# A change to a kernel

A Trainium2 kernel in raw Bass. Each change is traced through the code before it is run; then its result is given, and at the end why.

## The inputs

From the reference program:

~~~python
kernel_name = 'mk_prb_d1_jaxref_r8_66ae17'
_drawn_inputs = setup_inputs
def setup_inputs(seed: int=0):
    np.random.seed(seed)
    _w = jnp.asarray
    def _L0_attn_setup():
        import jax, jax.numpy as jnp
        import numpy as np
        HIDDEN = 256
        HEADS = 16
        HEAD_DIM = HIDDEN // HEADS
        NEG = -10000000000.0
        key = jax.random.key(seed)
        k1, k2, k3 = jax.random.split(key, 3)
        x = jax.random.normal(k1, (2, 256, HIDDEN), dtype=jnp.float32)
        w_qkv = jax.random.normal(k2, (HIDDEN, 3 * HIDDEN), dtype=jnp.float32) / np.sqrt(HIDDEN)
        w_out = jax.random.normal(k3, (HIDDEN, HIDDEN), dtype=jnp.float32) / np.sqrt(HIDDEN)
        return {'x': x, 'w_qkv': w_qkv, 'w_out': w_out}
    _L0_attn_in = _L0_attn_setup()
    def _L0_ffn_setup():
        import jax, jax.numpy as jnp
        import numpy as np
        BF16 = jnp.bfloat16
        E4M3 = jnp.float8_e4m3fn
        FEATURES = 256
        HIDDEN = 1024
        B, S = (4, 256)
        def _qdot(x, w, out_dtype=BF16):
            return jnp.dot(x.astype(E4M3), w.astype(E4M3), preferred_element_type=out_dtype)
        key = jax.random.key(seed)
        k1, k2, k3 = jax.random.split(key, 3)
        x = jax.random.normal(k1, (B, S, FEATURES), dtype=BF16)
        w_gating = jax.random.normal(k2, (2, FEATURES, HIDDEN), dtype=jnp.float32) / np.sqrt(FEATURES)
        w_linear = jax.random.normal(k3, (HIDDEN, FEATURES), dtype=jnp.float32) / np.sqrt(HIDDEN)
        return {'x': x, 'w_gating': w_gating, 'w_linear': w_linear}
    _L0_ffn_in = _L0_ffn_setup()
    _d = {'L0_attn_x': _L0_attn_in['x'], 'L0_attn_w_qkv': _L0_attn_in['w_qkv'], 'L0_attn_w_out': _L0_attn_in['w_out'], 'L0_ffn_w_gating': _L0_ffn_in['w_gating'], 'L0_ffn_w_linear': _L0_ffn_in['w_linear']}
    _x0 = _d['L0_attn_x']
    _d['L0_attn_x'] = jax.random.normal(jax.random.fold_in(jax.random.key(seed), 1), (16, 256, 256), dtype=_x0.dtype)
    del _x0
    return _d
def setup_inputs(seed=0):
    import zlib
    import numpy as np
    out = dict(_drawn_inputs(seed))
    spreads = {}
    factors = {}
    for name, (base, spread) in spreads.items():
        noise = np.random.default_rng([zlib.crc32(name.encode()), seed]).standard_normal(out[name].shape)
        drawn = base * np.exp(spread * noise) if base else spread * noise
        out[name] = jnp.asarray(drawn.astype(out[name].dtype))
    for name, factor in factors.items():
        out[name] = (out[name] * factor).astype(out[name].dtype)
    return out
~~~

## The kernel

This version passes the check below. Parts that the changes do not touch are left out, as marked.

~~~python
from contextlib import ExitStack
import concourse.bass as bass
from concourse import mybir
F32 = mybir.dt.float32
F32R = mybir.dt.float32r
BF16 = mybir.dt.bfloat16
FP8 = mybir.dt.float8e4
ALU = mybir.AluOpType
ACT = mybir.ActivationFunctionType
AXIS_X = mybir.AxisListType.X
P = 128
EPS = 1e-5
MASKED = -1e30
def attention_ffn(nc, x, w_qkv, w_out, w_gating, w_linear, out):
    B, S, D = x.shape
    H = 16
    DH = D // H
    HID = w_linear.shape[0]
    KD = D // P
    TILES = B * S // P
    CT = 4
    C = CT * P
    CHUNKS = TILES // CT
# ... lines 24 to 30 stand in the diff
    ROW = P // 2 - 1
    WARM_UP = 30
    Q_SCALE = DH ** -0.5
    QLO, QHI, KHI, KLO = range(4)
    x_tiles = x.rearrange("b (t p) d -> p (b t) d", p=P)
    out_tiles = out.rearrange("b (t p) d -> b p t d", p=P)
    xt_store = nc.dram_tensor("xt_store", (B, P, 2 * KD, S), F32, kind="Internal").ap()
    ctx = ExitStack()
    with ctx:
        def sb(name, shape, dt):
            return ctx.enter_context(nc.sbuf_tensor(name, shape, dt))
        def sem(name):
            return ctx.enter_context(nc.semaphore(name))
        xres = sb("xres", [P, TILES, D], F32)
        stack = [sb(f"stack{i}", [P, PAIRS, 2, S], F32R) for i in range(NB)]
        arena = sb("arena", [P, UNITS, 2, 512], F32)
        wg_raw = arena[:, :, :, :].rearrange("p n e b -> p (n e b)")[:, 0:2 * KD * HID].rearrange("p (g k n) -> p g k n", g=2, k=KD)
        wl_raw = arena[:, :, :, :].rearrange("p n e b -> p (n e b)")[:, 2 * KD * HID:2 * KD * HID + J * D].rearrange("p (j n) -> p j n", j=J)
        w_raw = sb("w_raw", [P, KD, 4 * D], F32)
        wq_part = sb("wq_part", [P, 2, KD, 4 * D], F32R)
        wg8 = sb("wg8", [P, 2, KD, HID], FP8)
        wl8 = sb("wl8", [P, J, D], FP8)
        xn = sb("xn", [P, CT, D], F32)
# ... lines 54 to 57 left out
        ffn = sb("ffn", [P, 2, 2, D], BF16)
        stats = sb("stats", [P, CT, 6], F32)
        mean_var = sb("mean_var", [P, CT, 2], F32)
        var_eps = sb("var_eps", [P, CT], F32)
        rstd = sb("rstd", [P, CT], F32)
        minus_half = sb("minus_half", [P, CT], F32)
        ident = sb("ident", [P, P], F32)
        zeros = sb("zeros", [2 * DH, S], F32)
        causal = sb("causal", [P, QT, P], BF16)
        masked = sb("masked", [P, 3, 512], BF16)
        xs = [sb(f"xs{i}", [P, 2, KD, S], F32R) for i in range(2)]
# ... lines 69 to 79 stand in the diff
        max_ps, exp_ps, pv_ps, misc = ps[:, 0:3, :], ps[:, 3:5, :], ps[:, 5, :], ps[:, 6:8, :]
        down_ps = [misc[:, 0, :], misc[:, 1, :]]
        x0_in = [sem(f"x0_in{i}") for i in range(2)]
        x_in = [sem(f"x_in{i}") for i in range(CHUNKS - 1)]
        wg_in = [sem(f"wg_in{i}") for i in range(2)]
        wl_in, wq_in = sem("wl_in"), sem("wq_in")
        wg_cast = [sem(f"wg_cast{i}") for i in range(2)]
        wl_cast, wq_scaled, wq_hi_done, wq_split = sem("wl_cast"), sem("wq_scaled"), sem("wq_hi_done"), sem("wq_split")
        const_step, consts = sem("const_step"), sem("consts")
        stats_step, stats_done, eps_added, rstd_done, xn_done = sem("stats_step"), sem("stats_done"), sem("eps_added"), sem("rstd_done"), sem("xn_done")
        xt_ready, xt_hi, x8_done, xt_lo, xt_stored = sem("xt_ready"), sem("xt_hi"), sem("x8_done"), sem("xt_lo"), sem("xt_stored")
        gate_ready, up_ready, gelu_done, act_done = sem("gate_ready"), sem("up_ready"), sem("gelu_done"), sem("act_done")
        down_ready, ffn_done, residual_done = sem("down_ready"), sem("ffn_done"), sem("residual_done")
        xs_in = [sem(f"xs_in{i}") for i in range(2)]
        qk_ready = [sem(f"qk_ready{i}") for i in range(2)]
        qk_hi = [sem(f"qk_hi{i}") for i in range(2)]
        qk_lo = [sem(f"qk_lo{i}") for i in range(2)]
        v_ones, stack_zero, stack_ones = sem("v_ones"), sem("stack_zero"), sem("stack_ones")
# ... lines 98 to 109 stand in the diff
            for c in range(CHUNKS):
                step(c, c < CHUNKS - 1, c < CHUNKS - 2)
                if c >= CHUNKS - 3 and c < CHUNKS - 1:
                    project(c - CHUNKS + 3)
        def at(c, n):
            return isinstance(c, int) and c == n
        def by_head(w, which):
            return w.rearrange("p (g j u d) -> p g u d j", g=2, u=2, d=DH) if which < 2 else w
        def by_row(w, which):
            return w.rearrange("p (g u d j) -> p g u d j", g=2, u=2, d=DH) if which < 2 else w
        def settled(eng):
            eng.nop(nofuse=True)
        def has(b):
            return 0 <= b < B
        @block.sync
        def _(sp):
            def load_x(c, n, done):
                sp.dma_start(xres[:, c * CT:(c + n) * CT, :], x_tiles[:, c * CT:(c + n) * CT, :]).then_inc(done, 16)
            for i in range(2):
                half = slice(i * CT // 2, (i + 1) * CT // 2)
                sp.dma_start(xres[:, half, :], x_tiles[:, half, :]).then_inc(x0_in[i], 16)
# ... lines 131 to 137 left out
            sp.dma_start(wl_raw, w_linear.rearrange("(j p) n -> p j n", p=P)).then_inc(wl_in, 16)
# ... lines 139 to 148 left out
            sp.dma_start(w_raw[:, :, 3 * D:4 * D], w_out.rearrange("(k p) n -> p k n", p=P)).then_inc(wq_in, 16)
            load_x(4, 1, x_in[3])
            for c in range(1, CHUNKS - 3):
# ... lines 152 to 154 left out
                if c == 1:
                    sp.wait_ge(v_ones, 4)
                sp.dma_start(stack[c - 1][3:P:4, :, :, :].rearrange("p j a s -> p (j a) s").bitcast(F32),
                             zeros[:, :].unsqueeze(1).broadcast_to([2 * DH, 2 * PAIRS, S])).then_inc(stack_zero, 16)
            sp.wait_ge(stack_zero, 16 * NB)
# ... lines 160 to 163 left out
            def load_xs(b):
                if b >= 2:
                    sp.wait_ge(v_ready, b - 1)
                if b == 2:
                    sp.wait_ge(xt_stored, 16 * (B - 4))
                if b == 3:
                    sp.wait_ge(xt_stored, 16 * B)
                sp.dma_start(xs[b % 2][:, :, :, :].rearrange("p a k s -> p (a k) s").bitcast(F32),
                             xt_store[b]).then_inc(xs_in[b % 2], 16)
            def fill_stack(b, g):
                sp.wait_ge(qk_lo[g], b + 1)
                if b >= NB:
                    sp.wait_ge(exp_ready, UNITS * (b - NB) + 3 * (g + 1))
                half = slice(4 * g, 4 * g + 4)
# ... lines 178 to 186 stand in the diff
            sp.wait_ge(xt_stored, 16 * (B - 6))
            load_xs(0)
            load_xs(1)
            store_xt(CHUNKS - 3)
            for g in range(2):
                fill_stack(0, g)
            store_xt(CHUNKS - 2)
            load_xs(2)
            sp.wait_ge(stack_ones, 16 * NB)
# ... lines 196 to 212 stand in the diff
        def _(pool):
            chain = [0]
            def link(ins):
                chain[0] += 1
                ins.then_inc(const_step, 1)
                pool.wait_ge(const_step, chain[0])
            nc.gpsimd.memset(minus_half[:], -0.5)
            nc.gpsimd.memset(ident[:], 0.0)
            link(nc.gpsimd.memset(causal[:], 0.0))
            link(nc.gpsimd.affine_select(ident[:], ident[:], pattern=[[1, P]], compare_op=ALU.not_equal, fill=1.0,
                                         base=0, channel_multiplier=-1))
            nc.gpsimd.affine_select(causal[:, 1, :], causal[:, 1, :], pattern=[[-1, P]], compare_op=ALU.is_ge,
                                    fill=MASKED, base=0, channel_multiplier=1).then_inc(consts, 1)
            def find_rstd(c):
                pool.wait_ge(stats_done, c + 1)
                settled(pool)
                nc.gpsimd.tensor_scalar(var_eps[:], mean_var[:, :, 1], EPS, None, ALU.add).then_inc(eps_added, 1)
# ... lines 230 to 233 left out
            def step(c, has_next, has_stats):
                if has_stats:
                    find_rstd(c + 2)
                for i in range(2):
                    pool.wait_ge(ffn_done, 2 * c + i + 1)
                    t = c * CT + 2 * i
                    nc.gpsimd.tensor_tensor(xres[:, bass.ds(t, 2), :], xres[:, bass.ds(t, 2), :], ffn[:, i],
                                            ALU.add).then_inc(residual_done, 1)
                if at(c, 1):
                    pool.wait_ge(wq_in, 32)
# ... lines 244 to 259 stand in the diff
                return xres[:, bass.ds(c * CT + i, 1), :].rearrange("p a d -> p (a d)")
            def find_stats(c, i):
                if at(c, 0) and i % 2 == 0:
                    dve.wait_ge(x0_in[i // 2], 16)
                elif i == 0:
# ... lines 265 to 268 left out
            def aggregate(c):
                dve.wait_ge(stats_step, c + 1)
                settled(dve)
                for i in range(CT):
                    last = nc.vector.bn_aggr(mean_var[:, i, :], stats[:, i, :])
                last.then_inc(stats_done, 1)
            def normalize(c, i):
                if i == 0:
                    dve.wait_ge(rstd_done, c + 1)
                    if not at(c, 0):
                        dve.wait_ge(xt_ready, KD * c)
# ... lines 280 to 283 left out
            def split_xt(c):
                for k in range(KD):
                    dve.wait_ge(xt_hi, KD * c + k + 1)
                    nc.vector.tensor_tensor(xt_part[:, 1, k, :], xt_ps[k][:], xt_part[:, 0, k, :].bitcast(F32),
                                            ALU.subtract).then_inc(xt_lo, 1)
# ... lines 289 to 304 left out
            def split_wq(i):
                cols = slice(i * D, (i + 1) * D)
                dve.wait_ge(wq_hi_done, i + 1)
                for k in range(KD):
                    last = nc.vector.tensor_tensor(by_row(wq_part[:, 1, k, cols], i), by_head(w_raw[:, k, cols], i),
                                                   by_row(wq_part[:, 0, k, cols].bitcast(F32), i), ALU.subtract)
                last.then_inc(wq_split, 1)
            def step(c, has_next, has_stats):
                for j in range(J):
# ... lines 314 to 316 left out
                    nc.vector.tensor_tensor(act8[:, j, :], up_ps[j % 2][:], gate[:, j % 2, :], ALU.mult, saturate=False).then_inc(act_done, 1)
# ... lines 318 to 322 left out
                    for i in range(CT):
                        find_stats(c + 2, i)
                if has_next:
                    split_xt(c + 1)
                if has_stats:
# ... lines 328 to 402 stand in the diff
                for k in range(KD):
                    act.wait_ge(xt_ready, KD * c + k + 1)
                    settled(act)
                    nc.scalar.copy(x8[:, k, :], xt_ps[k][:], saturate=False).then_inc(x8_done, 1)
                if c >= 1:
                    act.wait_ge(xt_stored, 16 * (C // S) * c)
                for k in range(KD):
                    nc.scalar.copy(xt_part[:, 0, k, :], xt_ps[k][:]).then_inc(xt_hi, 1)
            evacuate_xt(0)
            def step(c, has_next, has_stats):
                for j in range(J):
# ... lines 414 to 417 left out
                    if at(c, 0) and j == 1:
                        half = slice(HID // 2, HID)
                        act.wait_ge(wg_in[1], 16)
                        nc.scalar.copy(wg8[:, 0, :, half], wg_raw[:, 0, :, half], saturate=False).then_inc(wg_cast[1], 1)
                    if at(c, 0) and j >= J // 2:
                        rows = slice(2 * j - J, 2 * j - J + 2)
                        act.wait_ge(wl_in, 16)
                        nc.scalar.copy(wl8[:, rows, :], wl_raw[:, rows, :], saturate=False).then_inc(wl_cast, 1)
                    if 2 <= c <= 5 and j == 4:
                        if c == 2:
                            act.wait_ge(wq_scaled, 1)
                        cols = slice((c - 2) * D, (c - 1) * D)
                        for k in range(KD):
                            last = nc.scalar.copy(by_row(wq_part[:, 0, k, cols], c - 2), by_head(w_raw[:, k, cols], c - 2))
                        last.then_inc(wq_hi_done, 1)
                if has_next:
                    evacuate_xt(c + 1)
                for i in range(2):
                    act.wait_ge(down_ready, 2 * c + i + 1)
# ... lines 437 to 447 stand in the diff
                    act.wait_ge(v_ones, 3)
# ... lines 449 to 496 stand in the diff
                pe.wait_ge(xn_done, c + 1)
                for k in range(KD):
                    if c >= 1:
                        pe.wait_ge(xt_lo, KD * (c - 1) + k + 1)
                    for i in range(CT):
                        last = nc.tensor.transpose(xt_ps[k][:, i * P:(i + 1) * P], xn[:, i, k * P:(k + 1) * P], ident[:])
                    last.then_inc(xt_ready, 1)
            pe.wait_ge(consts, 1)
            def keep_warm(n):
                for i in range(n):
                    nc.tensor.transpose(gate_ps[1][:, 0:P], ident[:], ident[:])
# ... lines 508 to 511 left out
            def step(c, has_next, has_stats):
                started = c >= 1
                pe.wait_ge(x8_done, KD * (c + 1))
                for j in range(J):
# ... lines 516 to 520 left out
                    for k in range(KD):
                        last = nc.tensor.matmul(gate_ps[j % 2][:], wg8[:, 0, k, j * P:(j + 1) * P], x8[:, k, :],
                                                start=(k == 0), stop=(k == KD - 1))
                    last.then_inc(gate_ready, 1)
# ... lines 525 to 527 left out
                    for k in range(KD):
                        last = nc.tensor.matmul(up_ps[j % 2][:], wg8[:, 1, k, j * P:(j + 1) * P], x8[:, k, :],
                                                start=(k == 0), stop=(k == KD - 1))
                    last.then_inc(up_ready, 1)
                if has_next:
                    transpose_x(c + 1)
                if not started:
# ... lines 535 to 541 stand in the diff
                    for t in range(2):
                        for j in range(J):
                            tok = (2 * i + t) * P
                            if i == t == 0 and j in (0, J - 1):
                                pe.wait_ge(act_done, J * c + (J - 1 if j == 0 else J))
                                settled(pe)
                            last = nc.tensor.matmul(down_ps[i][:, t * D:(t + 1) * D], act8[:, j, tok:tok + P], wl8[:, j, :],
                                                    start=(j == 0), stop=(j == J - 1))
                    last.then_inc(down_ready, 1)
            TERMS = [(a, z, kt) for a, z in ((0, 0), (0, 1), (1, 0)) for kt in range(KD)]
            def project_qk(b, u):
                if u == 0:
                    pe.wait_ge(xs_in[b % 2], 16 * (b // 2 + 1))
# ... lines 555 to 561 stand in the diff
                for t in range(QT):
                    for i, (a, z, kt) in enumerate(TERMS):
                        last = nc.tensor.matmul(misc[:, 0, t * D:(t + 1) * D], xs[b % 2][:, z, kt, t * P:(t + 1) * P],
                                                wq_part[:, a, kt, 2 * D:3 * D], start=(i == 0), stop=(i == len(TERMS) - 1))
                last.then_inc(v_ready, 1)
# ... lines 567 to 578 stand in the diff
                st = stack[b % NB]
                if n % 3 == 0:
                    pe.wait_ge(stacked[n // 3], 48 * (b + 1))
                if 2 * unit - 1 >= 1:
                    pe.wait_ge(max_done, 2 * unit - 1)
                heads, qt = (4, 0) if n % 3 == 0 else (2, 1)
                width = 512 // heads
                j0 = n // 3 * 4 + (n % 3 - 1) * 2 if qt else n // 3 * 4
                for i in range(heads):
                    for u in range(2):
                        rows = slice(64 * u, 64 * u + ROW)
                        last = nc.tensor.matmul(max_ps[:, (2 * unit + u) % 3, i * width:(i + 1) * width],
                                                st[rows, j0 + i, 0, qt * P:(qt + 1) * P], st[rows, j0 + i, 1, 0:width],
                                                start=True, stop=True)
                last.then_inc(max_ready, 1)
# ... lines 594 to 601 stand in the diff
                width = 512 // heads
                j0 = n // 3 * 4 if kt else n // 3 * 4 + (n % 3 - 1) * 2
                for i in range(heads):
                    for u in range(2):
                        rows = slice(64 * u, 64 * u + ROW + 1)
                        last = nc.tensor.matmul(exp_ps[:, u, i * width:(i + 1) * width],
# ... lines 608 to 715 stand in the diff
    import numpy as _np
    import concourse.bacc as _bacc
    from concourse import mybir as _mybir
    from concourse.bass_utils import run_bass_kernel_spmd as _run
# ... lines 720 to 732 left out
~~~

## The check

Each version is built for the chip and then run in the instruction-level simulator with its race detector on. The run must end, and the outputs must be finite and agree with the reference within bounds. A version can fail by a data race, a semaphore race, a deadlock, NaN or inf, wrong values, a read of memory that it has not written, or a refusal by the build. The simulator fills memory that was never written with NaN and refuses most reads of bytes that still belong to an earlier tile.

## Change 1, to the kernel above

~~~diff
--- before.py
+++ after.py
@@ -24,7 +24,6 @@
     J = HID // P
     QT = S // P
     HG = 4
-    G = H // HG
     PAIRS = H // 2
     UNITS = 6
     NB = 4
@@ -69,11 +68,13 @@
         qk_part = sb("qk_part", [P, 2, 4, S], F32R)
         v_aug = [sb(f"v_aug{i}", [P, QT, H, 2 * DH], F32) for i in range(3)]
         row_max = sb("row_max", [P, 2, QT, H], F32)
-        neg_max = sb("neg_max", [H, S], F32R)
-        o_raw = w_raw[:, 1, :].rearrange("p (g s) -> p g s", g=G)
+        neg_max = [sb(f"neg_max{i}", [PAIRS, S], F32R) for i in range(2)]
+        qk_raw = w_raw[:, 1, :].rearrange("p (g a s) -> p g a s", g=2, a=2)
         y = [w_raw[:, 0, i * QT * D:(i + 1) * QT * D].rearrange("p (t d) -> p t d", t=QT) for i in range(2)]
-        r_den = sb("r_den", [P, QT, H], F32)
-        o_norm = xn[:, 0:QT, :]
+        r_den = sb("r_den", [P, H], F32)
+        o_by_q = xn[:, 0:2, :].rearrange("p t s -> p (t s)")
+        ot_raw = xn[:, 2:4, :]
+        o_norm = sb("o_norm", [P, S], F32)
         ot_part = xt_part[:, :, :, 0:S]
         ps = ctx.enter_context(nc.psum_tensor("ps", [P, 8, 512], F32))
         gate_ps, up_ps, xt_ps = [ps[:, i, :] for i in (0, 1)], [ps[:, i, :] for i in (2, 3)], [ps[:, i, :] for i in (4, 5)]
@@ -98,12 +99,16 @@
         v_ready, v_done = sem("v_ready"), sem("v_done")
         stacked = [sem(f"stacked{i}") for i in range(2)]
         max_ready, max_done = sem("max_ready"), sem("max_done")
-        maxt_ready, neg_done, neg_in = sem("maxt_ready"), sem("neg_done"), sem("neg_in")
-        exp_ready, exp_done, p_masked = sem("exp_ready"), sem("exp_done"), sem("p_masked")
-        pv_ready, o_raw_done = sem("pv_ready"), sem("o_raw_done")
-        o_ready, den_done, o_norm_done = sem("o_ready"), sem("den_done"), sem("o_norm_done")
-        ot_ready, ot_hi, ot_lo = sem("ot_ready"), sem("ot_hi"), sem("ot_lo")
-        y_ready, y_done = sem("y_ready"), sem("y_done")
+        qk_copied = [sem(f"qk_copied{i}") for i in range(2)]
+        maxt_ready = [sem(f"maxt_ready{i}") for i in range(2)]
+        neg_done = [sem(f"neg_done{i}") for i in range(2)]
+        neg_in = [sem(f"neg_in{i}") for i in range(2)]
+        exp_ready, exp_done = sem("exp_ready"), sem("exp_done")
+        p_masked = [sem(f"p_masked{i}") for i in range(2)]
+        pv_ready, o_by_q_done = sem("pv_ready"), sem("o_by_q_done")
+        den_done, o_norm_done = sem("den_done"), sem("o_norm_done")
+        ot_ready, ot_hi, ot_lo, ot_used = sem("ot_ready"), sem("ot_hi"), sem("ot_lo"), sem("ot_used")
+        y_copied, y_done = sem("y_copied"), sem("y_done")
         y_stored = [sem(f"y_stored{i}") for i in range(2)]
         block = ctx.enter_context(nc.Block())
         def ffn_steps(step, project):
@@ -178,9 +183,10 @@
                 for slot, parts in enumerate((slice(QHI, KLO), slice(QHI, KLO + 1, 2), slice(QLO, KLO, 2))):
                     sp.dma_start(stack[b % NB][slot:P:4, half, :, :].bitcast(F32),
                                  qk_part[:, g, parts, :].bitcast(F32)).then_inc(stacked[g], 16)
-            def place_max(b):
-                sp.wait_ge(neg_done, b + 1)
-                sp.dma_start(stack[b % NB][ROW:P:64, :, 0, :].bitcast(F32), neg_max[:, :].bitcast(F32)).then_inc(neg_in, 16)
+            def place_max(b, c):
+                sp.wait_ge(neg_done[c], b + 1)
+                sp.dma_start(stack[b % NB][ROW:P:64, 4 * c:4 * c + 4, 0, :].bitcast(F32),
+                             neg_max[c][:, :].bitcast(F32)).then_inc(neg_in[c], 16)
             def store_y(b):
                 sp.wait_ge(y_done, b + 1)
                 sp.dma_start(out_tiles[b], y[b % 2][:, :, :]).then_inc(y_stored[b % 2], 16)
@@ -196,17 +202,19 @@
             for g in range(2):
                 fill_stack(1, g)
             store_xt(CHUNKS - 1)
-            for s in range(B + 4):
-                if has(s - 1):
-                    place_max(s - 1)
+            for s in range(B + 5):
+                if s >= 2 and has(s):
+                    fill_stack(s, 1)
+                if has(s - 1):
+                    place_max(s - 1, 1)
                 if s >= 1 and has(s + 1):
-                    fill_stack(s + 1, 1)
-                if has(s - 3):
-                    store_y(s - 3)
-                if has(s + 2):
-                    fill_stack(s + 2, 0)
+                    fill_stack(s + 1, 0)
                 if has(s + 3):
                     load_xs(s + 3)
+                if has(s - 4):
+                    store_y(s - 4)
+                if has(s):
+                    place_max(s, 0)
             for i in range(2):
                 sp.wait_ge(y_stored[i], 16 * (B // 2))
         @block.gpsimd
@@ -244,16 +252,48 @@
                     nc.gpsimd.tensor_scalar(w_raw[:, :, 0:D], w_raw[:, :, 0:D], Q_SCALE, None, ALU.mult).then_inc(wq_scaled, 1)
             nc.gpsimd.memset(zeros[:, :], 0.0).then_inc(v_ones, 1)
             nc.gpsimd.memset(v_aug[2][:, :, :, :], 1.0).then_inc(v_ones, 1)
-            ffn_steps(step, lambda b: None)
+            def split_qk(b, g):
+                pool.wait_ge(qk_hi[g], b + 1)
+                nc.gpsimd.tensor_tensor(qk_part[:, g, QLO:KLO + 1:3, :], qk_raw[:, g, :, :], qk_part[:, g, QHI:KLO, :].bitcast(F32),
+                                        ALU.subtract).then_inc(qk_lo[g], 1)
+            def first_batches(b):
+                for g in range(2):
+                    split_qk(b, g)
+            ffn_steps(step, first_batches)
             def mask(b, n):
                 pool.wait_ge(exp_done, UNITS * b + n + 1)
                 width = P if n % 3 == 0 else 2 * P
                 diag = arena[:, n, :, :].rearrange("p e (h q) -> p (e h) q", q=width)[:, :, 0:P]
                 nc.gpsimd.affine_select(diag, diag, pattern=[[0, 1024 // width], [1, P]], compare_op=ALU.is_ge, fill=0.0,
-                                        base=0, channel_multiplier=-1).then_inc(p_masked, 1)
-            for b in range(B):
-                for n in range(UNITS):
-                    mask(b, n)
+                                        base=0, channel_multiplier=-1).then_inc(p_masked[n // 3], 1)
+            def split_ot(b, c):
+                pool.wait_ge(ot_hi, 2 * b + c + 1)
+                nc.gpsimd.tensor_tensor(ot_part[:, 1, c, :], ot_raw[:, c, :], ot_part[:, 0, c, :].bitcast(F32),
+                                        ALU.subtract).then_inc(ot_lo, 1)
+            def add_x(b):
+                pool.wait_ge(y_copied, b + 1)
+                nc.gpsimd.tensor_tensor(y[b % 2][:, :, :], y[b % 2][:, :, :], xres[:, b * QT:(b + 1) * QT, :], ALU.add).then_inc(y_done, 1)
+            for s in range(B + 5):
+                if has(s - 2):
+                    mask(s - 2, 5)
+                if has(s - 3):
+                    split_ot(s - 3, 1)
+                if s >= 1 and has(s + 1):
+                    split_qk(s + 1, 0)
+                if has(s - 1):
+                    mask(s - 1, 1)
+                    mask(s - 1, 2)
+                if has(s - 4):
+                    add_x(s - 4)
+                if s >= 1 and has(s + 1):
+                    split_qk(s + 1, 1)
+                if has(s - 1):
+                    mask(s - 1, 3)
+                    mask(s - 1, 4)
+                if has(s - 2):
+                    split_ot(s - 2, 0)
+                if has(s):
+                    mask(s, 0)
         @block.vector
         def _(dve):
             def tile(c, i):
@@ -328,75 +368,59 @@
                     aggregate(c + 2)
                 if 2 <= c <= 5:
                     split_wq(c - 2)
-            def split_qk(b, u):
-                dve.wait_ge(qk_hi[u], b + 1)
-                nc.vector.tensor_tensor(qk_part[:, u, QLO:KLO + 1:3, :], misc[:, 1 - u, :].rearrange("p (a s) -> p a s", a=2),
-                                        qk_part[:, u, QHI:KLO, :].bitcast(F32), ALU.subtract).then_inc(qk_lo[u], 1)
-            def first_batches(b):
-                for g in range(2):
-                    split_qk(b, g)
-            ffn_steps(step, first_batches)
+            ffn_steps(step, lambda b: None)
             def find_max(b, n):
                 dve.wait_ge(max_ready, UNITS * b + n + 1)
+                if n == 0 and b >= 2:
+                    dve.wait_ge(maxt_ready[1], b - 1)
                 heads, qt = (4, 0) if n % 3 == 0 else (2, 1)
                 width = 512 // heads
                 j0 = n // 3 * 4 + (n % 3 - 1) * 2 if qt else n // 3 * 4
                 for u in range(2):
                     place = (2 * (UNITS * b + n) + u) % 3
                     for i in range(heads):
-                        col = PAIRS * u + j0 + i
+                        col = PAIRS * (n // 3) + 4 * u + j0 % 4 + i
                         last = nc.vector.tensor_tensor_reduce(
                             masked[:, place, i * width:(i + 1) * width], max_ps[:, place, i * width:(i + 1) * width],
                             causal[:, 1 - qt:2, :].rearrange("p a k -> p (a k)"), 1.0, -3e38,
                             ALU.add, ALU.max, row_max[:, b % 2, qt, col:col + 1])
                     last.then_inc(max_done, 1)
-            def negate_max(b):
-                dve.wait_ge(maxt_ready, b + 1)
+            def o_to_rows(b, c):
+                dve.wait_ge(pv_ready, 2 * b + c + 1)
+                nc.vector.transpose(o_by_q, pv_ps).then_inc(o_by_q_done, 1)
+            def normalize_o(b, c):
+                done = 2 * b + c + 1
+                o = o_by_q.rearrange("p (k e) -> p k e", e=2 * DH)
+                dve.wait_ge(o_by_q_done, done)
+                nc.vector.reciprocal(r_den[:, :], o[:, :, DH]).then_inc(den_done, 1)
+                dve.wait_ge(den_done, done)
+                nc.vector.tensor_tensor(o_norm[:, :].rearrange("p (k u d) -> p u k d", u=2, d=DH),
+                                        o.rearrange("p (u k) e -> p u k e", u=2)[:, :, :, 0:DH],
+                                        r_den[:, :].rearrange("p (u k) -> p u k", u=2).unsqueeze(3).broadcast_to([P, 2, S // 32, DH]),
+                                        ALU.mult).then_inc(o_norm_done, 1)
+                dve.wait_ge(o_norm_done, done)
                 if b >= 1:
-                    dve.wait_ge(neg_in, 16 * b)
-                nc.vector.tensor_scalar(neg_max[:, :], misc[0:H, 0, 0:S], -1.0, None, ALU.mult).then_inc(neg_done, 1)
-            def normalize_o(b):
-                o_ps = misc[:, :, :].rearrange("p t (h e) -> p t h e", h=H)
-                dve.wait_ge(o_ready, b + 1)
-                nc.vector.reciprocal(r_den[:], o_ps[:, :, :, DH]).then_inc(den_done, 1)
-                dve.wait_ge(den_done, b + 1)
-                nc.vector.tensor_tensor(o_norm[:, :, :].rearrange("p t (h d) -> p (t h) d", h=H),
-                                        misc[:, :, :].rearrange("p t (h e) -> p (t h) e", h=H)[:, :, 0:DH],
-                                        r_den[:, :, :].rearrange("p t h -> p (t h)").unsqueeze(2).broadcast_to([P, QT * H, DH]),
-                                        ALU.mult).then_inc(o_norm_done, 1)
-            def split_ot(b):
-                dve.wait_ge(ot_hi, b + 1)
-                nc.vector.tensor_tensor(ot_part[:, 1], misc[:, 1, :].rearrange("p (c s) -> p c s", c=KD),
-                                        ot_part[:, 0].bitcast(F32), ALU.subtract).then_inc(ot_lo, 1)
-            def add_y(b):
-                dve.wait_ge(y_ready, b + 1)
-                if b >= 2:
-                    dve.wait_ge(y_stored[b % 2], 16 * (b // 2))
-                nc.vector.tensor_tensor(y[b % 2][:, :, :], misc[:, 1, :].rearrange("p (t d) -> p t d", t=QT),
-                                        xres[:, b * QT:(b + 1) * QT, :], ALU.add).then_inc(y_done, 1)
-            for s in range(B + 4):
-                if has(s - 3):
-                    split_ot(s - 3)
+                    dve.wait_ge(ot_lo, done - 2)
+                nc.vector.transpose(ot_raw[:, c, :], o_norm[:, :]).then_inc(ot_ready, 1)
+            for s in range(B + 3):
                 if has(s - 1):
                     find_max(s - 1, 5)
-                if s >= 1 and has(s + 1):
-                    split_qk(s + 1, 1)
-                if has(s - 3):
-                    add_y(s - 3)
-                if has(s - 1):
-                    negate_max(s - 1)
+                if has(s - 2):
+                    o_to_rows(s - 2, 0)
                 if has(s):
                     find_max(s, 0)
                     find_max(s, 1)
-                if has(s + 2):
-                    split_qk(s + 2, 0)
+                if has(s - 2):
+                    normalize_o(s - 2, 0)
                 if has(s):
                     find_max(s, 2)
+                if has(s - 2):
+                    o_to_rows(s - 2, 1)
+                if has(s):
                     find_max(s, 3)
+                    find_max(s, 4)
                 if has(s - 2):
-                    normalize_o(s - 2)
-                if has(s):
-                    find_max(s, 4)
+                    normalize_o(s - 2, 1)
         @block.scalar
         def _(act):
             def evacuate_xt(c):
@@ -437,11 +461,16 @@
                     if c >= 1:
                         act.wait_ge(residual_done, 2 * c + i - 1)
                     nc.scalar.copy(ffn[:, i], down_ps[i].rearrange("p (t d) -> p t d", t=2)).then_inc(ffn_done, 1)
-            def evacuate_qk(b, u):
-                act.wait_ge(qk_ready[u], b + 1)
+            def copy_qk(b, g):
+                act.wait_ge(qk_ready[g], b + 1)
                 if b >= 1:
-                    act.wait_ge(stacked[u], 48 * b)
-                nc.scalar.copy(qk_part[:, u, QHI:KLO, :], misc[:, 1 - u, :].rearrange("p (a s) -> p a s", a=2)).then_inc(qk_hi[u], 1)
+                    act.wait_ge(qk_lo[g], b)
+                nc.scalar.copy(qk_raw[:, g, :, :], misc[:, 1, :].rearrange("p (a s) -> p a s", a=2)).then_inc(qk_copied[g], 1)
+            def round_qk(b, g):
+                act.wait_ge(qk_copied[g], b + 1)
+                if b >= 1:
+                    act.wait_ge(stacked[g], 48 * b)
+                nc.scalar.copy(qk_part[:, g, QHI:KLO, :], qk_raw[:, g, :, :]).then_inc(qk_hi[g], 1)
             def evacuate_v(b):
                 act.wait_ge(v_ready, b + 1)
                 if b < 3:
@@ -449,48 +478,68 @@
                 else:
                     act.wait_ge(pv_ready, 2 * (b - 2))
                 nc.scalar.copy(v_aug[b % 3][:, :, :, 0:DH], misc[:, 0, :].rearrange("p (t h d) -> p t h d", t=QT, h=H)).then_inc(v_done, 1)
-            def save_o(b, u):
-                act.wait_ge(pv_ready, 2 * b + u + 1)
+            def negate_max(b, c):
+                act.wait_ge(maxt_ready[c], b + 1)
                 if b >= 1:
-                    act.wait_ge(o_ready, b)
-                nc.scalar.copy(o_raw[:, 2 * u:2 * u + 2, :], pv_ps.rearrange("p (g s) -> p g s", g=2)).then_inc(o_raw_done, 1)
+                    act.wait_ge(neg_in[c], 16 * b)
+                nc.scalar.mul(neg_max[c][:, :], misc[0:PAIRS, 1 - c, 0:S], -1.0).then_inc(neg_done[c], 1)
             def exponent(b, n):
                 act.wait_ge(exp_ready, UNITS * b + n + 1)
                 if b >= 1 and n % 3 == 0:
                     act.wait_ge(pv_ready, 2 * (b - 1) + n // 3 + 1)
                 nc.scalar.activation(arena[:, n, :, :], exp_ps, ACT.Exp).then_inc(exp_done, 1)
-            def round_ot(b):
-                act.wait_ge(ot_ready, b + 1)
+            def round_ot(b, c):
+                act.wait_ge(ot_ready, 2 * b + c + 1)
                 if b == 0:
                     act.wait_ge(xt_stored, 16 * B)
-                nc.scalar.copy(ot_part[:, 0], misc[:, 1, :].rearrange("p (c s) -> p c s", c=KD)).then_inc(ot_hi, 1)
+                else:
+                    act.wait_ge(ot_used, 2 * b + c - 1)
+                nc.scalar.copy(ot_part[:, 0, c, :], ot_raw[:, c, :]).then_inc(ot_hi, 1)
+            def copy_y(b):
+                act.wait_ge(ot_used, 2 * b + 2)
+                if b >= 2:
+                    act.wait_ge(y_stored[b % 2], 16 * (b // 2))
+                nc.scalar.copy(y[b % 2][:, :, :], misc[:, 0, :].rearrange("p (t d) -> p t d", t=QT)).then_inc(y_copied, 1)
             def first_batches(b):
-                for g in range(2):
-                    evacuate_qk(b, g)
+                copy_qk(b, 0)
+                round_qk(b, 0)
                 if b == 0:
                     evacuate_v(0)
+                copy_qk(b, 1)
+                round_qk(b, 1)
             ffn_steps(step, first_batches)
             for s in range(B + 4):
+                if has(s - 1):
+                    negate_max(s - 1, 1)
+                    exponent(s - 1, 1)
                 if has(s - 3):
-                    round_ot(s - 3)
+                    round_ot(s - 3, 1)
                 if s >= 1 and has(s + 1):
-                    evacuate_qk(s + 1, 1)
-                if has(s - 2):
-                    exponent(s - 2, 3)
-                    save_o(s - 2, 0)
-                    exponent(s - 2, 4)
-                    exponent(s - 2, 5)
-                if has(s + 2):
-                    evacuate_qk(s + 2, 0)
-                if has(s - 1):
-                    exponent(s - 1, 0)
+                    copy_qk(s + 1, 1)
+                if has(s - 1):
+                    exponent(s - 1, 2)
                 if has(s + 1):
                     evacuate_v(s + 1)
+                if has(s - 1):
+                    exponent(s - 1, 3)
+                if has(s):
+                    negate_max(s, 0)
                 if has(s - 2):
-                    save_o(s - 2, 1)
-                if has(s - 1):
-                    exponent(s - 1, 1)
-                    exponent(s - 1, 2)
+                    round_ot(s - 2, 0)
+                if has(s - 1):
+                    exponent(s - 1, 4)
+                if s >= 1 and has(s + 1):
+                    round_qk(s + 1, 1)
+                if has(s - 1):
+                    exponent(s - 1, 5)
+                if has(s - 3):
+                    copy_y(s - 3)
+                if has(s + 2):
+                    copy_qk(s + 2, 0)
+                if has(s):
+                    exponent(s, 0)
+                if has(s + 2):
+                    round_qk(s + 2, 0)
         @block.tensor
         def _(pe):
             def transpose_x(c):
@@ -535,7 +584,7 @@
                     pe.wait_ge(wl_cast, J // 2)
                 for i in range(2):
                     if c >= CHUNKS - 2:
-                        pe.wait_ge(*((v_done, 1) if i == 0 and c == CHUNKS - 2 else (qk_lo[1 - i], c - CHUNKS + 3)))
+                        pe.wait_ge(*((qk_copied[1], c - CHUNKS + 3) if i == 1 else (v_done, 1) if c == CHUNKS - 2 else (ffn_done, 2 * c - 1)))
                     elif started:
                         pe.wait_ge(ffn_done, 2 * (c - 1) + i + 1)
                         settled(pe)
@@ -555,7 +604,7 @@
                 for s in range(2):
                     col = s * D + u * P
                     for i, (a, z, kt) in enumerate(TERMS):
-                        last = nc.tensor.matmul(misc[:, 1 - u, s * S:(s + 1) * S], wq_part[:, a, kt, col:col + P],
+                        last = nc.tensor.matmul(misc[:, 1, s * S:(s + 1) * S], wq_part[:, a, kt, col:col + P],
                                                 xs[b % 2][:, z, kt, :], start=(i == 0), stop=(i == len(TERMS) - 1))
                 last.then_inc(qk_ready[u], 1)
             def project_v(b):
@@ -567,12 +616,12 @@
             def first_batches(b):
                 if b == 0:
                     pe.wait_ge(wq_split, 4)
-                for g in range(2):
-                    pe.wait_ge(ffn_done, 2 * (CHUNKS - 2 + b) - g)
-                    project_qk(b, g)
+                pe.wait_ge(ffn_done, 2 * (CHUNKS - 2 + b))
+                project_qk(b, 0)
                 if b == 0:
-                    pe.wait_ge(qk_lo[1], 1)
                     project_v(0)
+                pe.wait_ge(qk_copied[0], b + 1)
+                project_qk(b, 1)
             ffn_steps(step, first_batches)
             def max_scores(b, n):
                 unit = UNITS * b + n
@@ -594,8 +643,8 @@
             def exp_scores(b, n):
                 unit = UNITS * b + n
                 st = stack[b % NB]
-                if n == 0:
-                    pe.wait_ge(neg_in, 16 * (b + 1))
+                if n % 3 == 0:
+                    pe.wait_ge(neg_in[n // 3], 16 * (b + 1))
                 if unit >= 1:
                     pe.wait_ge(exp_done, unit)
                 heads, kt = (4, 1) if n % 3 == 0 else (2, 0)
@@ -608,108 +657,88 @@
                                                 st[rows, j0 + i, 1, kt * P:(kt + 1) * P], st[rows, j0 + i, 0, kt * P:S],
                                                 start=True, stop=True)
                 last.then_inc(exp_ready, 1)
-            def times_v(b, g):
+            def times_v(b, c):
                 va = v_aug[b % 3]
-                n1, n0 = g // 2 * 3, g // 2 * 3 + 1 + g % 2
-                pe.wait_ge(p_masked, UNITS * b + n0 + 1)
-                if g == 0:
+                pe.wait_ge(p_masked[c], 3 * (b + 1))
+                if c == 0:
                     pe.wait_ge(v_done, b + 1)
-                if g % 2 == 0 and 2 * b + g // 2 >= 1:
-                    pe.wait_ge(o_raw_done, 2 * b + g // 2)
-                at = (g % 2) * S
-                for kt in range(QT):
-                    for i in range(HG):
-                        j, u = i // 2, i % 2
-                        if kt == 0:
-                            cols = arena[:, n0, u, j * S:(j + 1) * S]
-                        else:
-                            cols = arena[:, n1, u, (2 * (g % 2) + j) * P:(2 * (g % 2) + j + 1) * P]
-                        last = nc.tensor.matmul(pv_ps[32 * i:32 * i + 32, at + kt * P:at + S], va[:, kt, HG * g + i, :], cols,
-                                                start=(kt == 0), stop=(kt == QT - 1), tile_position=(0, 32 * i),
+                if 2 * b + c >= 1:
+                    pe.wait_ge(o_by_q_done, 2 * b + c)
+                for u in range(2):
+                    for kt in range(QT):
+                        for i in range(HG):
+                            if kt == 0:
+                                cols = arena[:, 3 * c + 1 + i // 2, u, i % 2 * S:(i % 2 + 1) * S]
+                            else:
+                                cols = arena[:, 3 * c, u, i * P:(i + 1) * P]
+                            last = nc.tensor.matmul(pv_ps[32 * i:32 * i + 32, u * S + kt * P:(u + 1) * S],
+                                                    va[:, kt, 2 * (HG * c + i) + u, :], cols,
+                                                    start=(kt == 0), stop=(kt == QT - 1), tile_position=(0, 32 * i),
+                                                    skip_group_check=True)
+                last.then_inc(pv_ready, 1)
+            def transpose_max(b, c):
+                pe.wait_ge(max_done, 2 * UNITS * b + UNITS * (c + 1))
+                for t in range(QT):
+                    last = nc.tensor.transpose(misc[0:PAIRS, 1 - c, t * P:(t + 1) * P],
+                                               row_max[:, b % 2, t, PAIRS * c:PAIRS * (c + 1)], ident[:])
+                last.then_inc(maxt_ready[c], 1)
+            def project_out(b, c):
+                pe.wait_ge(ot_lo, 2 * b + c + 1)
+                for t in range(QT):
+                    for i, (a, z) in enumerate(((0, 0), (0, 1), (1, 0))):
+                        last = nc.tensor.matmul(misc[:, 0, t * D:(t + 1) * D], ot_part[:, z, c, t * P:(t + 1) * P],
+                                                wq_part[:, a, c, 3 * D:4 * D], start=(c == t == i == 0), stop=(c == 1 and i == 2),
                                                 skip_group_check=True)
-                if g % 2 == 1:
-                    last.then_inc(pv_ready, 1)
-            def transpose_max(b):
-                pe.wait_ge(max_done, 2 * UNITS * (b + 1))
-                for t in range(QT):
-                    last = nc.tensor.transpose(misc[0:H, 0, t * P:(t + 1) * P], row_max[:, b % 2, t, :], ident[:])
-                last.then_inc(maxt_ready, 1)
-            def transpose_o(b):
-                pe.wait_ge(o_raw_done, 2 * (b + 1))
-                for t in range(QT):
-                    for g in range(G):
-                        last = nc.tensor.transpose(misc[:, t, g * P:(g + 1) * P], o_raw[:, g, t * P:(t + 1) * P], ident[:])
-                last.then_inc(o_ready, 1)
-            def transpose_back(b):
-                pe.wait_ge(o_norm_done, b + 1)
-                for c in range(KD):
-                    for t in range(QT):
-                        last = nc.tensor.transpose(misc[:, 1, c * S + t * P:c * S + (t + 1) * P],
-                                                   o_norm[:, t, c * P:(c + 1) * P], ident[:])
-                last.then_inc(ot_ready, 1)
-            def project_out(b):
-                pe.wait_ge(ot_lo, b + 1)
-                for t in range(QT):
-                    for i, (a, z, c) in enumerate(TERMS):
-                        last = nc.tensor.matmul(misc[:, 1, t * D:(t + 1) * D], ot_part[:, z, c, t * P:(t + 1) * P],
-                                                wq_part[:, a, c, 3 * D:4 * D], start=(i == 0), stop=(i == len(TERMS) - 1))
-                last.then_inc(y_ready, 1)
+                last.then_inc(ot_used, 1)
             pe.wait_ge(act_done, J * CHUNKS)
             for s in range(B + 4):
                 if has(s - 1):
-                    max_scores(s - 1, 4)
-                if has(s - 2):
-                    times_v(s - 2, 0)
-                if has(s - 3):
-                    transpose_back(s - 3)
+                    exp_scores(s - 1, 0)
+                if has(s):
+                    max_scores(s, 0)
+                if has(s - 1):
+                    pe.wait_ge(*((y_copied, s - 3) if s >= 4 else (v_done, s + 1)))
+                    transpose_max(s - 1, 1)
                 if s >= 1 and has(s + 1):
-                    pe.wait_ge(*((o_norm_done, s - 2) if s >= 3 else (v_done, s + 1)))
+                    pe.wait_ge(qk_copied[0], s + 2)
                     project_qk(s + 1, 1)
-                if has(s - 2):
-                    exp_scores(s - 2, 3)
-                if has(s - 1):
-                    max_scores(s - 1, 5)
+                if has(s):
+                    max_scores(s, 1)
+                if has(s - 1):
+                    exp_scores(s - 1, 1)
+                if has(s + 1):
+                    pe.wait_ge(*((neg_done[1], s) if s >= 1 else (ffn_done, 2 * CHUNKS - 1)))
+                    project_v(s + 1)
+                if has(s - 1):
+                    exp_scores(s - 1, 2)
+                if has(s):
+                    max_scores(s, 2)
                 if has(s - 2):
                     times_v(s - 2, 1)
+                if has(s - 1):
+                    exp_scores(s - 1, 3)
+                if has(s):
+                    max_scores(s, 3)
+                    pe.wait_ge(*((qk_copied[1], min(s + 2, B)) if s >= 1 else (ffn_done, 2 * CHUNKS)))
+                    transpose_max(s, 0)
                 if has(s - 3):
-                    project_out(s - 3)
-                if has(s - 2):
-                    exp_scores(s - 2, 4)
-                if has(s):
-                    max_scores(s, 0)
-                if has(s - 1):
-                    pe.wait_ge(*((qk_lo[1], s + 2) if has(s + 1) else (o_norm_done, s - 2)))
-                    transpose_max(s - 1)
+                    pe.wait_ge(*((v_done, s + 2) if has(s + 1) else (neg_done[1], s) if has(s - 1) else (y_copied, s - 3)))
+                    project_out(s - 3, 0)
+                if has(s - 1):
+                    exp_scores(s - 1, 4)
+                if has(s):
+                    max_scores(s, 4)
+                if has(s - 3):
+                    project_out(s - 3, 1)
                 if has(s + 2):
-                    pe.wait_ge(*((y_done, s - 2) if s >= 3 else (qk_lo[0], s + 2) if s >= 1 else (ffn_done, 2 * CHUNKS)))
+                    pe.wait_ge(neg_done[0], s + 1)
                     project_qk(s + 2, 0)
-                if has(s - 2):
-                    exp_scores(s - 2, 5)
-                if has(s):
-                    max_scores(s, 1)
-                if has(s + 1):
-                    pe.wait_ge(*((neg_done, s) if s >= 1 else (ffn_done, 2 * CHUNKS - 1)))
-                    project_v(s + 1)
-                if has(s):
-                    max_scores(s, 2)
-                if has(s - 1):
-                    exp_scores(s - 1, 0)
-                if has(s - 2):
-                    times_v(s - 2, 2)
-                    times_v(s - 2, 3)
-                if has(s):
-                    max_scores(s, 3)
-                if has(s - 1):
-                    exp_scores(s - 1, 1)
-                if has(s - 2):
-                    pe.wait_ge(*((v_done, s + 2) if has(s + 1) else (neg_done, s) if has(s - 1) else (o_norm_done, s - 2)))
-                    if has(s + 2):
-                        pe.wait_ge(qk_lo[0], s + 3)
-                    elif s >= 3:
-                        pe.wait_ge(y_done, s - 2)
-                    transpose_o(s - 2)
-                if has(s - 1):
-                    exp_scores(s - 1, 2)
+                if has(s - 1):
+                    exp_scores(s - 1, 5)
+                if has(s):
+                    max_scores(s, 5)
+                if has(s - 1):
+                    times_v(s - 1, 0)
 _INS = ["L0_attn_x", "L0_attn_w_qkv", "L0_attn_w_out", "L0_ffn_w_gating", "L0_ffn_w_linear"]
 _OUTS = [((16, 256, 256), "float32")]
 def kernel(**inputs):
~~~

### Trace

1. Hunks, in order.
- `G` dropped; its users `o_raw` and `transpose_o` go too.
- Buffers: `neg_max[0..1]` [8,256]; `qk_raw` aliases `w_raw[:, 1, :]`; `o_by_q`, `ot_raw` alias `xn`; new `o_norm`; `r_den` [128,16].
- Semaphores: `qk_copied`, `maxt_ready`, `neg_done`, `neg_in`, `p_masked` per half; `ot_used`, `y_copied`, `o_by_q_done`.
- SP: `place_max(b, c)`; loop reordered.
- Pool: takes `split_qk`, `split_ot`, `add_x`; mask loop reordered.
- DVE: new `row_max` column; `o_to_rows`, `normalize_o` with 32×32 transposes.
- ACT: `copy_qk`, `round_qk`, `negate_max`, `round_ot`, `copy_y`; loop reordered.
- PE: `down_ps` waits; `project_qk` always into `misc[:, 1]` (bank 7); new `times_v`, `transpose_max`, `project_out` into bank 6; loop reordered.

2. Legality. Pool operands `qk_raw`, `qk_part`, `ot_raw`, `ot_part`, `y`, `xres` are all SBUF, so the PSUM ban on GpSimd is respected. `nc.vector.transpose(o_by_q, pv_ps)` is [128,512] fp32 on both sides, multiples of 32; whether a PSUM source is accepted, the Trainium skill does not say. `place_max` writes 2 partitions × 4 × 256 from 8 × 256: equal counts. Space growth is about 2 KiB per partition.

3. Layout. `col = PAIRS*(n//3) + 4*u + j0%4 + i` gives 8c+4u+j, which matches `stack[ROW:P:64, 4c:4c+4]` in order (u, j). `times_v` puts head 2(4c+i)+u at partitions 32i, columns u·256. After the block transpose, block k = 8u+kq holds query 32kq+r with e=16 as the denominator. `o_norm` is ordered (k u d); the second transpose gives partition 32i+16u+d = feature 128c+32i+16u+d. That agrees with K-tile c of `w_out`. In `project_out`, only c=t=i=0 starts; t=1 overwrites on cleared bits, c=1 accumulates; no other bank 6 writer sits between the halves.

4. Deadlock, round by round. Does Pool stall with `mask(s-1,0)` in round s-1 while PE issues `exp_scores(s-1,0)` at the top of round s? Take s=1. `exp_scores(0,0)` needs `neg_in[0]`≥16: `place_max(0,0)` is last in SP round 0, needing `negate_max(0,0)` in ACT round 0, needing `transpose_max(0,0)` in PE round 0. That needs `max_done`≥6, `find_max(0,0..2)` in DVE round 0. All lie earlier. ACT round 0 runs `copy_qk(2,0)`, `exponent(0,0)`, `round_qk(2,0)`; the last needs `stacked[0]`≥96 from the prologue. Pool round 1 runs `split_qk(2,0)`, then `mask(0,1)`. PE round 1 `project_qk(2,1)` needs `qk_copied[0]`≥3, already posted. No cycle at the start.

5. Middle round, s=5. PE: `max_scores(5,0)` needs `stacked[0]`≥288, from `fill_stack(5,0)` in SP round 4. That needs `qk_lo[0]`≥6 (Pool round 4) and `exp_ready`≥6·1+3, long met. `max_scores(5,3)` needs `fill_stack(5,1)`, first in SP round 5, needing `split_qk(5,1)` in Pool round 4 and `round_qk(5,1)` in ACT round 4, whose wait `stacked[1]`≥240 is `fill_stack(4,1)`, SP round 4. `times_v(3,1)` needs `p_masked[1]`≥12: masks 3, 4 in Pool round 4, mask 5 first in round 5, after `exponent(3,5)` in ACT round 4. `o_by_q_done`≥7 comes from `o_to_rows(3,0)`, DVE round 5, after `find_max(4,5)`. `project_out(2,1)` needs `ot_lo`≥6: `split_ot(2,1)` in Pool round 5, `round_ot(2,1)` in ACT round 5, waiting `ot_used`≥4 (`project_out(1,1)`, round 4). `project_out(2,0)` needs `split_ot(2,0)` from round 4; `round_ot(2,0)` waits `ot_used`≥3, `project_out(1,0)` in PE round 4, which precedes `exp_scores(3,4)`. `load_xs(8)` waits `v_ready`≥7, `project_v(6)`, which waits `neg_done[1]`≥5, not on SP. Everything resolves.

6. Tail. ACT runs to s=19, `copy_y(15)` at s=18; Pool `add_x(15)` at s=19; SP `store_y(15)` at s=19; DVE s=17 finishes `normalize_o(15,1)`. Counts complete.

7. PSUM bank 7 users per round: `project_qk(s+1,1)` after `qk_copied[0]`≥s+2, `transpose_max(s,0)` after `qk_copied[1]`, `project_qk(s+2,0)` after `neg_done[0]`≥s+1. At s=15, `transpose_max(15,0)` waits `qk_copied[1]`≥16; the earlier reader `negate_max(14,0)` is covered because `exp_scores(14,0)` waited `neg_in[0]`≥240. Bank 6: `transpose_max(s-1,1)` after `y_copied`≥s-3, `project_v` after `neg_done[1]`, `project_out` after `v_done`≥s+2. These close too.

8. `o_by_q` reuse. `o_to_rows(b,1)` overwrites what `normalize_o(b,0)` read; DVE itself waited `o_norm_done` there. `o_norm` rewrite at (b,1) against the transpose of (b,0): the reciprocal waits `o_by_q_done`, a later DVE instruction's completion; the DVE queue is strict FIFO, which makes this likely ordered. `ot_raw[:, c]` waits `ot_lo`≥done-2, which follows `ot_hi`. `pv_ps` is guarded by `o_by_q_done`.

9. `qk_raw` against `w_raw` readers. `copy_qk(0,0)` follows `qk_ready`, behind `wq_split`≥4, which covers all readers. `copy_qk(b,g)` waits `qk_lo[g]`≥b, which follows `round_qk` through `qk_hi`. `round_qk` waits `stacked[g]`≥48b before `qk_part` is rewritten; `split_qk` inherits it.

10. Semaphore `stacked[g]` with the old/new SP order: waits are at full 48 multiples, and the next fill depends on `round_qk` having passed its wait. Is PE's wait `stacked[0]`≥48(b+1) ordered before `fill_stack(b+1,0)` increments? For b=0,1 the prologue is unchanged, with batch 1 fills unordered against PE's wait of 48, but ordered after ACT observed 48, so the count is unambiguous. The same holds for later b.

11. `ot_part` aliases `xt_part`. `round_ot(0,0)` waits `xt_stored`≥256; `split_ot(0,c)` follows `ot_hi`. For b≥1, `ot_used`≥2b+c-1 frees half c. Sound.

12. `arena` unit n. `exponent(b,3)` waits `pv_ready`≥2b, `times_v(b-1,1)`; units 1, 2, 4, 5 follow behind on ACT. `mask` waits `exp_done`. `row_max`: `find_max(b,0)` waits `maxt_ready[1]`≥b-1, after both transposes of b-2. `v_aug[b%3]`: `evacuate_v(s+1)` waits `pv_ready`≥2(s-1), `times_v(s-2,1)` in PE round s, whose needs lie in earlier ACT work. Does PE reach it without `v_done`? `v_done`≥s+2 is waited later, at `project_out`. Closed.

13. FFN end. At c=6, i=1 waits `qk_copied[1]`≥1; c=7, i=0 waits `ffn_done`≥13, i=1 `qk_copied[1]`≥2. `project_v(0)` writes bank 6 behind `ffn_done`≥12; `project_qk(1,0)` behind 14. `y` write waits `y_stored`, which follows `add_x`; `add_x` reads `xres` written earlier by Pool on the same partitions, and Pool has since waited on `qk_hi` and others. The residual of chunk 7 is ordered before `add_x(14)` by a chain: `y_copied`≥15, behind it `ot_used`≥30, behind it `ot_lo`≥30, which Pool's own `split_ot(14,1)` posts after that residual. The weakest link is the `o_by_q` and `ot_raw` first writes over `xn`, whose PE readers precede `pv_ready` in matmul order.

14. Weighing. No certain fault was found. The possible ones are a detector report on same-engine Pool or DVE accesses, then a refusal of the PSUM-source transpose. The riskiest new access is bank 6 under `project_out`, closed by `pe.wait_ge(v_done, s + 2)` and `y_copied`. The version is expected to pass.

Verdict before the run: it passes the check (chance of passing: 62 in 100).

### Result

The version passed the check. It also gave the right result on a Trainium2 chip.

## Why change 1 passed

A near version failed with a data race:

~~~text
PsumBankConflict: PSUM bank conflict (core 0): Activation READ(ps) and the earlier PE WRITE(ps) both use PSUM bank 6, partitions 0-31, and nothing orders them: the earlier instruction is PE instruction #2974 and engine Activation is only synchronized with PE instructions through #2968.
Prior Instruction I-7019 :  PE Matmult out=[dt.float32@ps_set+3328:[[4096, 128], [1, 256]]] in=[dt.float32r@wq_part_set+3840:[[4096, 128], [1, 256]], dt.float32r@xt_part_set+640:[[2048, 128], [1, 128]]] start_tensor_calc=False stop_tensor_calc=True tile_size=(128, 128) tile_position=(0, 0)  update:S[ot_used]++1
[cut]
~~~

From that version to this one:

~~~diff
--- before.py
+++ after.py
@@ -109,5 +109,5 @@
         den_done, o_norm_done = sem("den_done"), sem("o_norm_done")
         ot_ready, ot_hi, ot_lo, ot_used = sem("ot_ready"), sem("ot_hi"), sem("ot_lo"), sem("ot_used")
-        y_ready, y_copied, y_done = sem("y_ready"), sem("y_copied"), sem("y_done")
+        y_copied, y_done = sem("y_copied"), sem("y_done")
         y_stored = [sem(f"y_stored{i}") for i in range(2)]
         block = ctx.enter_context(nc.Block())
@@ -497,5 +497,5 @@
                 nc.scalar.copy(ot_part[:, 0, c, :], ot_raw[:, c, :]).then_inc(ot_hi, 1)
             def copy_y(b):
-                act.wait_ge(y_ready, b + 1)
+                act.wait_ge(ot_used, 2 * b + 2)
                 if b >= 2:
                     act.wait_ge(y_stored[b % 2], 16 * (b // 2))
@@ -688,9 +688,7 @@
                     for i, (a, z) in enumerate(((0, 0), (0, 1), (1, 0))):
                         last = nc.tensor.matmul(misc[:, 0, t * D:(t + 1) * D], ot_part[:, z, c, t * P:(t + 1) * P],
-                                                wq_part[:, a, c, 3 * D:4 * D], start=(c == 0 and i == 0), stop=(c == 1 and i == 2),
+                                                wq_part[:, a, c, 3 * D:4 * D], start=(c == t == i == 0), stop=(c == 1 and i == 2),
                                                 skip_group_check=True)
                 last.then_inc(ot_used, 1)
-                if c == 1:
-                    pe.nop(nofuse=True).then_inc(y_ready, 1)
             pe.wait_ge(act_done, J * CHUNKS)
             for s in range(B + 4):
~~~

The easiest place to break was PSUM bank 6, `misc[:, 0, :]`, where `project_out` accumulates over c=0 and c=1 and `copy_y` reads the sum on ScalarE. `act.wait_ge(ot_used, 2 * b + 2)` keeps it right. `last.then_inc(ot_used, 1)` sits on the final matmul of each `project_out`, two increments per batch, so 2b+2 means the c=1 half is complete.

The near version waited on `y_ready`, posted by `pe.nop(nofuse=True)`. The Trainium skill, "PSUM — Partial Sum Buffer", states the rule: a nop waits only for earlier instructions to be dispatched, so its increment is no completion signal, and two engines on one bank and quadrant collide. The message agrees: I-7019 carries `update:S[ot_used]++1`, `stop_tensor_calc=True` and `ps_set+3328` (6·512+256, so t=1). It is PE instruction #2974, while Activation is synchronized only through #2968, six earlier, the length of one `project_out` call. The message is cut before the reader, but the wait in `copy_y` is the only Activation wait that differs between the two versions, so `copy_y` is the reader. On a chip the copy could collide and read wrong data (not run).

The near version's `start=(c == 0 and i == 0)` is a second fault by the same page: the start at t=1 clears the whole bank's written bits, so c=1 would overwrite the t=0 sum. `start=(c == t == i == 0)` removes it.

The trace in hindsight. The forecast was right. Step 14 named bank 6 under `project_out` as the riskiest access, but it and step 7 closed only the writer's side (`v_done`, `y_copied`). No step quoted `act.wait_ge(ot_used, 2 * b + 2)`, the wait the near version lacked. Step 3 read the single `start` correctly, and steps 4 to 6 ruled out deadlock. Step 13 rested on matmul order for `xn`; step 8 rested on a "likely" order. The result settles that the PSUM-source `nc.vector.transpose` builds and gave right values on the chip, and that the detector reported none of the same-engine Pool or DVE accesses.

To carry over. When the read of a matmul result out of PSUM moves to another engine or a new semaphore, check that the awaited increment is attached to the last matmul, to a later one or to a drain, or comes behind a drain or behind a wait on one of these, and is not just on a trailing nop, and that the count reaches the last half of the accumulation. Check the reader's wait as well as the next writer's.
